# First raw-Bass version of a layer that sums a layernormed phasor convolution and an FP4-quantised gated MLP, hand-synchronised over five engines

A Trainium2 kernel in raw Bass, reviewed for correctness before it was run.

## The reference

~~~python
import numpy as np
import jax
import jax.numpy as jnp
def _softmax(x, axis=-1):
    return jax.nn.softmax(x, axis=axis)
def _gelu(x):
    return jax.nn.gelu(x, approximate=True)
def _silu(x):
    return jax.nn.silu(x)
def _sigmoid(x):
    return jax.nn.sigmoid(x)
def _layernorm(x, axis=-1, eps=1e-05):
    m = jnp.mean(x, axis=axis, keepdims=True)
    v = jnp.var(x, axis=axis, keepdims=True)
    return (x - m) / jnp.sqrt(v + eps)
def _scatter_add(tgt, idx, src, axis=0):
    return tgt.at[idx].add(src)
def _segment_sum(src, seg, n):
    return jax.ops.segment_sum(src, seg, n)
kernel_name = 'mk_prb_d1_jaxref_r8_e799ad'
def setup_inputs(seed: int=0):
    np.random.seed(seed)
    _w = jnp.asarray
    def _L0_attn_setup():
        import jax, jax.numpy as jnp
        import numpy as np
        B, L, D = (4, 512, 128)
        PHAZOR_SCALE_START = 32.0
        PHAZOR_SCALE_END = 2048.0
        key = jax.random.key(seed)
        ks = jax.random.split(key, 7)
        x = jax.random.normal(ks[0], (B, L, D), dtype=jnp.float32)
        phazor_init_re = jax.random.normal(ks[1], (D,), dtype=jnp.float32)
        phazor_init_im = jax.random.normal(ks[2], (D,), dtype=jnp.float32)
        phazor_angle = jax.random.normal(ks[3], (D,), dtype=jnp.float32)
        ln_minus_ln_phazor_abs = jax.random.normal(ks[4], (D,), dtype=jnp.float32)
        last_conv_re = jax.random.normal(ks[5], (D,), dtype=jnp.float32)
        last_conv_im = jax.random.normal(ks[6], (D,), dtype=jnp.float32)
        ln_phazor_scale = jnp.exp(jnp.linspace(np.log(1.0 / PHAZOR_SCALE_START), np.log(1.0 / PHAZOR_SCALE_END), D)).astype(jnp.float32)
        return {'x': x, 'phazor_init_re': phazor_init_re, 'phazor_init_im': phazor_init_im, 'phazor_angle': phazor_angle, 'ln_minus_ln_phazor_abs': ln_minus_ln_phazor_abs, 'last_conv_re': last_conv_re, 'last_conv_im': last_conv_im, 'ln_phazor_scale': ln_phazor_scale}
    _L0_attn_in = _L0_attn_setup()
    def _L0_ffn_setup():
        import jax, jax.numpy as jnp
        import numpy as np
        BLOCK = 16
        _GRID = jnp.array([0.0, 0.5, 1.0, 1.5, 2.0, 3.0, 4.0, 6.0], dtype=jnp.float32)
        _MID = jnp.array([0.25, 0.75, 1.25, 1.75, 2.5, 3.5, 5.0], dtype=jnp.float32)
        def fp4_quant_dequant(x):
            shape = x.shape
            xb = x.reshape(shape[:-1] + (shape[-1] // BLOCK, BLOCK))
            scale = jnp.max(jnp.abs(xb), axis=-1, keepdims=True) / 6.0
            scale = jnp.maximum(scale, jnp.float32(1e-12))
            xn = xb / scale
            idx = jnp.searchsorted(_MID, jnp.abs(xn))
            q = _GRID[idx] * jnp.sign(xn) * scale
            return q.reshape(shape)
        def fp4_linear(x, w):
            xq = fp4_quant_dequant(x)
            wq = fp4_quant_dequant(w)
            return jnp.einsum('bsk,nk->bsn', xq, wq)
        key = jax.random.key(seed)
        k1, k2, k3, k4 = jax.random.split(key, 4)
        H, I = (128, 352)
        x = jax.random.normal(k1, (4, 512, H), dtype=jnp.float32)
        w_gate = jax.random.normal(k2, (I, H), dtype=jnp.float32) * 0.02
        w_up = jax.random.normal(k3, (I, H), dtype=jnp.float32) * 0.02
        w_down = jax.random.normal(k4, (H, I), dtype=jnp.float32) * 0.02
        return {'x': x, 'w_gate': w_gate, 'w_up': w_up, 'w_down': w_down}
    _L0_ffn_in = _L0_ffn_setup()
    _d = {'L0_attn_x': _L0_attn_in['x'], 'L0_attn_phazor_init_re': _L0_attn_in['phazor_init_re'], 'L0_attn_phazor_init_im': _L0_attn_in['phazor_init_im'], 'L0_attn_phazor_angle': _L0_attn_in['phazor_angle'], 'L0_attn_ln_minus_ln_phazor_abs': _L0_attn_in['ln_minus_ln_phazor_abs'], 'L0_attn_last_conv_re': _L0_attn_in['last_conv_re'], 'L0_attn_last_conv_im': _L0_attn_in['last_conv_im'], 'L0_attn_ln_phazor_scale': _L0_attn_in['ln_phazor_scale'], 'L0_ffn_w_gate': _L0_ffn_in['w_gate'], 'L0_ffn_w_up': _L0_ffn_in['w_up'], 'L0_ffn_w_down': _L0_ffn_in['w_down']}
    _x0 = _d['L0_attn_x']
    _d['L0_attn_x'] = jax.random.normal(jax.random.fold_in(jax.random.key(seed), 1), (4, 1024, 128), dtype=_x0.dtype)
    del _x0
    return _d
def reference(L0_attn_x, L0_attn_phazor_init_re, L0_attn_phazor_init_im, L0_attn_phazor_angle, L0_attn_ln_minus_ln_phazor_abs, L0_attn_last_conv_re, L0_attn_last_conv_im, L0_attn_ln_phazor_scale, L0_ffn_w_gate, L0_ffn_w_up, L0_ffn_w_down):
    def _L0_attn_ref(x, phazor_init_re, phazor_init_im, phazor_angle, ln_minus_ln_phazor_abs, last_conv_re, last_conv_im, ln_phazor_scale):
        import jax, jax.numpy as jnp
        import numpy as np
        B, L, D = (4, 512, 128)
        PHAZOR_SCALE_START = 32.0
        PHAZOR_SCALE_END = 2048.0
        b, length, d = x.shape
        dtype = x.dtype
        xc = x.astype(jnp.complex64)
        decay = jnp.exp(ln_minus_ln_phazor_abs)
        phazor = jnp.exp((phazor_angle * 1j - decay) * ln_phazor_scale)
        t = jnp.arange(length, dtype=jnp.float32)[:, None]
        phazor_progression = phazor[None, :] ** t
        phazor_init = phazor_init_re + 1j * phazor_init_im
        filt = phazor_progression * phazor_init[None, :]
        filter_fft = jnp.fft.fft(filt, n=2 * length, axis=0)
        x_fft = jnp.fft.fft(xc, n=2 * length, axis=1)
        conv_filter_x = jnp.fft.ifft(filter_fft[None] * x_fft, axis=1)[:, :length]
        last_conv = (last_conv_re + 1j * last_conv_im)[None, None, :]
        conv_with_past = conv_filter_x + last_conv * phazor_progression[None] * phazor[None, None, :]
        gate = 1.0 - jnp.exp(-decay * ln_phazor_scale)
        y = conv_with_past * gate
        return y.real.astype(dtype)
    def _L0_ffn_ref(x, w_gate, w_up, w_down):
        import jax, jax.numpy as jnp
        import numpy as np
        BLOCK = 16
        _GRID = jnp.array([0.0, 0.5, 1.0, 1.5, 2.0, 3.0, 4.0, 6.0], dtype=jnp.float32)
        _MID = jnp.array([0.25, 0.75, 1.25, 1.75, 2.5, 3.5, 5.0], dtype=jnp.float32)
        def fp4_quant_dequant(x):
            shape = x.shape
            xb = x.reshape(shape[:-1] + (shape[-1] // BLOCK, BLOCK))
            scale = jnp.max(jnp.abs(xb), axis=-1, keepdims=True) / 6.0
            scale = jnp.maximum(scale, jnp.float32(1e-12))
            xn = xb / scale
            idx = jnp.searchsorted(_MID, jnp.abs(xn))
            q = _GRID[idx] * jnp.sign(xn) * scale
            return q.reshape(shape)
        def fp4_linear(x, w):
            xq = fp4_quant_dequant(x)
            wq = fp4_quant_dequant(w)
            return jnp.einsum('bsk,nk->bsn', xq, wq)
        gate = fp4_linear(x, w_gate)
        y = fp4_linear(x, w_up)
        h = jax.nn.silu(gate) * y
        return fp4_linear(h, w_down)
    x = L0_attn_x
    xn = _layernorm(x, axis=-1)
    x = x + _L0_attn_ref(xn, L0_attn_phazor_init_re, L0_attn_phazor_init_im, L0_attn_phazor_angle, L0_attn_ln_minus_ln_phazor_abs, L0_attn_last_conv_re, L0_attn_last_conv_im, L0_attn_ln_phazor_scale) + _L0_ffn_ref(xn, L0_ffn_w_gate, L0_ffn_w_up, L0_ffn_w_down)
    return x
_drawn_inputs = setup_inputs
def setup_inputs(seed=0):
    import zlib
    import numpy as np
    out = dict(_drawn_inputs(seed))
    spreads = {}
    factors = {'L0_attn_last_conv_re': 53.045,
     'L0_attn_last_conv_im': 64.0,
     'L0_ffn_w_gate': 5.634,
     'L0_ffn_w_up': 5.477,
     'L0_ffn_w_down': 5.499,
     'L0_attn_phazor_init_im': 6.199,
     'L0_attn_phazor_angle': 5.148}
    for name, (base, spread) in spreads.items():
        noise = np.random.default_rng([zlib.crc32(name.encode()), seed]).standard_normal(out[name].shape)
        drawn = base * np.exp(spread * noise) if base else spread * noise
        out[name] = jnp.asarray(drawn.astype(out[name].dtype))
    for name, factor in factors.items():
        out[name] = (out[name] * factor).astype(out[name].dtype)
    return out
~~~

## The kernel

A first version; none has passed the check yet.

The kernel computes x plus a complex-phasor long convolution of the layernormed x plus an FP4 fake-quantised SwiGLU MLP of the same input. The convolution is demodulated into two real scans per channel, using sine and cosine tables built once, and is then modulated back. FP4 rounding adds a magnitude-dependent constant so that fp32 addition lands on the grid. Groups of 512 tokens are software-pipelined: the next group's quantisation runs beside the current group's MLP, with double buffers and one semaphore per kind of event.

~~~python
import math
import concourse.bass as bass
from concourse import mybir
from contextlib import ExitStack
def build(nc, x_in, params_in, w_in, out):
    F32, BF16, I32 = mybir.dt.float32, mybir.dt.bfloat16, mybir.dt.int32
    ALU = mybir.AluOpType
    ACT = mybir.ActivationFunctionType
    X_AXIS = mybir.AxisListType.X
    B, L, D = x_in.shape
    P = 128
    I = w_in.shape[1] - 6 * P
    NCH = 3
    ROWS = [min(P, I - P * c) for c in range(NCH)]
    BLK = 16
    TG = 4
    GT = TG * P
    HALVES = L // GT
    NT = B * L // P
    XB = D // BLK
    HB = I // BLK
    WB = w_in.shape[1] // BLK
    PAIR = TG // 2
    TINY = 1e-12
    NUDGE = 1.0 + 2.0 ** -22
    K = 2.0 ** 22
    FLOOR = 1.5 * K
    ROUND = 1.5 * 2.0 ** 23
    x_tiles = x_in.rearrange("b (h j p) d -> (b h) p j d", j=TG, p=P)
    out_tiles = out.rearrange("b (h j p) d -> (b h) p j d", j=TG, p=P)
    ctx = ExitStack()
    with ctx:
        def sb(name, shape, dt=F32):
            return ctx.enter_context(nc.sbuf_tensor(name, shape, dt))
        def ps(name):
            return ctx.enter_context(nc.psum_tensor(name, [P, 512], F32))
        def sem(name):
            return ctx.enter_context(nc.semaphore(name))
        x_all = sb("x_all", [P, NT, D])
        par = sb("par", [P, 7])
        w_raw = sb("w_raw", [P, WB * BLK])
        w_t = sb("w_t", [P, WB * BLK])
        w_big = sb("w_big", [P, WB * BLK], BF16)
        w_amax = sb("w_amax", [P, WB])
        w_scale = sb("w_scale", [P, WB])
        w_inv = sb("w_inv", [P, WB])
        wg_T = sb("wg_T", [P, I])
        wu_T = sb("wu_T", [P, I])
        wd_T = sb("wd_T", [P, NCH, D])
        ident = sb("ident", [P, P])
        steps_i = sb("steps_i", [P, L], I32)
        steps = sb("steps", [P, L])
        turns = sb("turns", [P, L])
        whole = sb("whole", [P, L])
        cos_t = sb("cos_t", [P, L])
        sin_t = sb("sin_t", [P, L])
        in_re = sb("in_re", [P, L])
        in_im = sb("in_im", [P, L])
        out_re = sb("out_re", [P, L])
        out_im = sb("out_im", [P, L])
        vec = sb("vec", [P, 24])
        expo = sb("expo", [P, 1], I32)
        bn = sb("bn", [P, NT, 6])
        mean = sb("mean", [P, NT])
        var = sb("var", [P, NT])
        half = sb("half", [P, NT], I32)
        rstd = sb("rstd", [P, NT])
        tmp = sb("tmp", [P, NT])
        xn = [sb(f"xn{k}", [P, GT]) for k in range(2)]
        xv = [sb(f"xv{k}", [P, GT]) for k in range(2)]
        xbig = [sb(f"xbig{k}", [P, GT], BF16) for k in range(2)]
        xq = [sb(f"xq{k}", [P, GT]) for k in range(2)]
        x_amax = [sb(f"x_amax{k}", [P, TG * XB]) for k in range(2)]
        x_scale = [sb(f"x_scale{k}", [P, TG * XB]) for k in range(2)]
        x_inv = [sb(f"x_inv{k}", [P, TG * XB]) for k in range(2)]
        xn_T = [sb(f"xn_T{k}", [P, GT]) for k in range(2)]
        xq_T = [sb(f"xq_T{k}", [P, GT]) for k in range(2)]
        u_re = [sb(f"u_re{k}", [P, GT]) for k in range(2)]
        u_im = [sb(f"u_im{k}", [P, GT]) for k in range(2)]
        g_re = [sb(f"g_re{k}", [P, GT]) for k in range(2)]
        g_im = [sb(f"g_im{k}", [P, GT]) for k in range(2)]
        y_re = [sb(f"y_re{k}", [P, GT]) for k in range(2)]
        y_im = [sb(f"y_im{k}", [P, GT]) for k in range(2)]
        silu = [sb(f"silu{k}", [P, I]) for k in range(2)]
        h = [sb(f"h{k}", [P, TG, I]) for k in range(2)]
        hv = [sb(f"hv{k}", [P, TG, I]) for k in range(2)]
        hbig = [sb(f"hbig{k}", [P, TG, I], BF16) for k in range(2)]
        ht = [sb(f"ht{k}", [P, PAIR, I]) for k in range(2)]
        hn = [sb(f"hn{k}", [P, TG, I], BF16) for k in range(2)]
        hq = [sb(f"hq{k}", [P, TG, I]) for k in range(2)]
        h_amax = [sb(f"h_amax{k}", [P, TG * HB]) for k in range(2)]
        h_scale = [sb(f"h_scale{k}", [P, TG * HB]) for k in range(2)]
        h_inv = [sb(f"h_inv{k}", [P, TG * HB]) for k in range(2)]
        hq_T = [sb(f"hq_T{k}", [P, NCH * P]) for k in range(2)]
        out_sb = [sb(f"out_sb{k}", [P, GT]) for k in range(2)]
        ps_gate = [ps("ps_gate0"), ps("ps_gate1")]
        ps_up = [ps("ps_up0"), ps("ps_up1")]
        ps_xT = ps("ps_xT")
        ps_hT = [ps("ps_hT0"), ps("ps_hT1")]
        ps_out = ps("ps_out")
        s_par = sem("par_loaded")
        s_w = sem("w_loaded")
        s_x = [sem(f"x_loaded{g}") for g in range(B * HALVES)]
        s_idz = sem("ident_zeroed")
        s_ident = sem("ident_ready")
        s_iota = sem("steps_ready")
        s_decay = sem("decay_ready")
        s_vec = sem("vec_step")
        s_turns = sem("turns_ready")
        s_sin = sem("sin_ready")
        s_tab = sem("table_step")
        s_outtab = sem("out_tables")
        s_wstep = sem("w_quant_step")
        s_wq = sem("w_quantised")
        s_wT = sem("w_transposed")
        s_wTc = sem("w_T_copied")
        s_ln = sem("ln_step")
        s_xn = sem("xn_ready")
        s_xam = sem("x_amax_ready")
        s_xsc = sem("x_scale_ready")
        s_xrc = sem("x_inv_ready")
        s_xv = sem("xv_ready")
        s_xabs = sem("xabs_ready")
        s_xbig = sem("xbig_ready")
        s_xt = sem("xt_ready")
        s_xr = sem("x_rounded")
        s_xq = sem("xq_ready")
        s_xnT = sem("xn_transposed")
        s_xnTc = sem("xn_T_copied")
        s_xqT = sem("xq_transposed")
        s_xqTc = sem("xq_T_copied")
        s_u = sem("u_ready")
        s_g = sem("scans_done")
        s_y = sem("y_parts_ready")
        s_gu = sem("gate_up_done")
        s_silu = sem("silu_done")
        s_h = sem("h_done")
        s_ham = sem("h_amax_ready")
        s_hsc = sem("h_scale_ready")
        s_hrc = sem("h_inv_ready")
        s_hv = sem("hv_ready")
        s_hbig = sem("hbig_ready")
        s_ht = sem("ht_ready")
        s_hn = sem("h_rounded")
        s_hq = sem("hq_ready")
        s_hT = sem("h_transposed")
        s_hTc = sem("h_T_copied")
        s_down = sem("out_tile_summed")
        s_oc = sem("out_copied")
        s_store = [sem("stored0"), sem("stored1")]
        block = ctx.enter_context(nc.Block())
        def blocks(ap):
            return ap.rearrange("p (b e) -> p b e", e=BLK)
        def spread(ap):
            return ap.unsqueeze(2).to_broadcast([ap.shape[0], ap.shape[1], BLK])
        NG = B * HALVES
        V_LR, V_LI = 5, 6
        (V_CR, V_CI, V_ANG, V_LND, V_LASTR, V_LASTI, V_SC) = range(7)
        @block.sync
        def _(sp):
            sp.dma_start(par[:, :], params_in[:, :]).then_inc(s_par, 16)
            sp.dma_start(w_raw[:, :], w_in[:, :]).then_inc(s_w, 16)
            for g in range(NG):
                sp.dma_start(x_all[:, g * TG:(g + 1) * TG, :], x_tiles[g]).then_inc(s_x[g], 16)
            def store(i, k):
                g = i * HALVES + k
                sp.wait_ge(s_oc, g + 1)
                sp.dma_start(out_tiles[bass.ds(g, 1)].rearrange("a p j d -> p (a j) d"),
                             out_sb[k][:, :].rearrange("p (j d) -> p j d", j=TG)).then_inc(s_store[k], 16)
            with sp.Fori(0, B) as i:
                for k in range(HALVES):
                    store(i, k)
            for k in range(HALVES):
                sp.wait_ge(s_store[k], 16 * B)
        @block.gpsimd
        def _(pool):
            pool.iota(steps_i[:, :], pattern=[[1, L]], base=0, channel_multiplier=0).then_inc(s_iota, 1)
            pool.memset(ident[:, :], 0.0).then_inc(s_idz, 1)
            pool.wait_ge(s_idz, 1)
            pool.affine_select(out=ident[:, :], in_=ident[:, :], compare_op=ALU.not_equal, fill=1.0,
                               base=0, pattern=[[-1, P]], channel_multiplier=1).then_inc(s_ident, 1)
            def quant_x(g, k):
                pool.wait_ge(s_xrc, g + 1)
                pool.tensor_tensor(blocks(xv[k][:, :]), blocks(xn[k][:, :]), spread(x_inv[k][:, :]),
                                   ALU.mult).then_inc(s_xv, 1)
            def round_x(g, k):
                pool.wait_ge(s_xbig, g + 1)
                pool.tensor_tensor(xv[k][:, :], xbig[k][:, :], xv[k][:, :], ALU.add).then_inc(s_xt, 1)
                pool.wait_ge(s_xt, g + 1)
                pool.tensor_tensor(xv[k][:, :], xv[k][:, :], xbig[k][:, :], ALU.subtract).then_inc(s_xr, 1)
                pool.wait_ge(s_xr, g + 1)
                pool.wait_ge(s_xsc, g + 1)
                pool.tensor_tensor(blocks(xq[k][:, :]), blocks(xv[k][:, :]), spread(x_scale[k][:, :]),
                                   ALU.mult).then_inc(s_xq, 1)
            def demodulate(g, k):
                t0 = k * GT
                pool.wait_ge(s_xnTc, g + 1)
                pool.tensor_tensor(u_re[k][:, :], xn_T[k][:, :], in_re[:, t0:t0 + GT], ALU.mult).then_inc(s_u, 1)
                pool.tensor_tensor(u_im[k][:, :], xn_T[k][:, :], in_im[:, t0:t0 + GT], ALU.mult).then_inc(s_u, 1)
            def modulate(g, k):
                t0 = k * GT
                pool.wait_ge(s_g, 2 * g + 1)
                pool.tensor_tensor(y_re[k][:, :], g_re[k][:, :], out_re[:, t0:t0 + GT], ALU.mult).then_inc(s_y, 1)
                pool.wait_ge(s_g, 2 * g + 2)
                pool.tensor_tensor(y_im[k][:, :], g_im[k][:, :], out_im[:, t0:t0 + GT], ALU.mult).then_inc(s_y, 1)
            def scale_h(g, k):
                for r in range(2):
                    pool.wait_ge(s_hn, 2 * g + r + 1)
                    pool.tensor_tensor(
                        blocks(hq[k][:, r * PAIR:(r + 1) * PAIR, :].rearrange("p j n -> p (j n)")),
                        blocks(hn[k][:, r * PAIR:(r + 1) * PAIR, :].rearrange("p j n -> p (j n)")),
                        spread(h_scale[k][:, r * PAIR * HB:(r + 1) * PAIR * HB]),
                        ALU.mult).then_inc(s_hq, 1)
            def step(i, k, last):
                g = i * HALVES + k
                if not last:
                    quant_x(g + 1, 1 - k)
                modulate(g, k)
                if not last:
                    round_x(g + 1, 1 - k)
                    demodulate(g + 1, 1 - k)
                scale_h(g, k)
            pool.wait_ge(s_outtab, 1)
            quant_x(0, 0)
            round_x(0, 0)
            demodulate(0, 0)
            with pool.Fori(0, B - 1) as i:
                for k in range(HALVES):
                    step(i, k, False)
            for k in range(HALVES):
                step(B - 1, k, k == HALVES - 1)
        @block.scalar
        def _(act):
            act.wait_ge(s_par, 16)
            act.activation(vec[:, 0:1], par[:, V_LND:V_LND + 1], ACT.Exp).then_inc(s_decay, 1)
            TURN = 2 * math.pi * (1 - 2.0 ** -22)
            act.wait_ge(s_turns, 1)
            act.activation(sin_t[:, :], turns[:, :], ACT.Sin, scale=TURN).then_inc(s_sin, 1)
            act.wait_ge(s_turns, 2)
            act.activation(cos_t[:, :], whole[:, :], ACT.Sin, scale=TURN).then_inc(s_sin, 1)
            for n, (src, dst) in enumerate([(ps_hT[0], wg_T[:, :]), (ps_hT[1], wu_T[:, :]),
                                            (ps_gate[0], wd_T[:, :, :].rearrange("p c n -> p (c n)"))]):
                act.wait_ge(s_wT, n + 1)
                if n < 2:
                    act.copy(dst, src[:, 0:I]).then_inc(s_wTc, 1)
                else:
                    for c in range(NCH):
                        m = act.copy(wd_T[0:ROWS[c], c, :], src[0:ROWS[c], c * P:(c + 1) * P])
                    m.then_inc(s_wTc, 1)
            def abs_x(g, k):
                act.wait_ge(s_xv, g + 1)
                act.activation(xbig[k][:, :], xv[k][:, :], ACT.Abs, scale=K).then_inc(s_xabs, 1)
            def copy_xnT(g, k):
                act.wait_ge(s_xnT, g + 1)
                act.copy(xn_T[k][:, :], ps_xT[:, :]).then_inc(s_xnTc, 1)
            def copy_xqT(g, k):
                act.wait_ge(s_xqT, g + 1)
                act.copy(xq_T[k][:, :], ps_xT[:, :]).then_inc(s_xqTc, 1)
            def silus(g, k, j0, j1):
                for j in range(j0, j1):
                    act.wait_ge(s_gu, TG * g + j + 1)
                    if j >= 2:
                        act.wait_ge(s_h, TG * g + j - 1)
                    act.activation(silu[j % 2][:, :], ps_gate[j % 2][:, 0:I], ACT.Silu).then_inc(s_silu, 1)
            def bigs(g, k, r):
                act.wait_ge(s_hv, 2 * g + r + 1)
                act.activation(hbig[k][:, r * PAIR:(r + 1) * PAIR, :], hv[k][:, r * PAIR:(r + 1) * PAIR, :],
                               ACT.Abs, scale=K).then_inc(s_hbig, 1)
            def copy_hT(g, k):
                for j in range(TG):
                    act.wait_ge(s_hT, TG * g + j + 1)
                    if j >= 2:
                        act.wait_ge(s_down, TG * g + j - 1)
                    act.copy(hq_T[j % 2][:, 0:I], ps_hT[j % 2][:, 0:I]).then_inc(s_hTc, 1)
            def copy_out(g, k, stored):
                act.wait_ge(s_down, TG * (g + 1))
                if stored is not None:
                    act.wait_ge(s_store[k], stored)
                act.copy(out_sb[k][:, :], ps_out[:, :]).then_inc(s_oc, 1)
            def step(i, k, last, stored):
                g = i * HALVES + k
                if not last:
                    copy_xnT(g + 1, 1 - k)
                    abs_x(g + 1, 1 - k)
                silus(g, k, 0, TG)
                bigs(g, k, 0)
                bigs(g, k, 1)
                if not last:
                    copy_xqT(g + 1, 1 - k)
                copy_hT(g, k)
                copy_out(g, k, stored)
            copy_xnT(0, 0)
            abs_x(0, 0)
            copy_xqT(0, 0)
            for k in range(HALVES):
                step(0, k, False, None)
            with act.Fori(1, B - 1) as i:
                for k in range(HALVES):
                    step(i, k, False, 16 * i)
            for k in range(HALVES):
                step(B - 1, k, k == HALVES - 1, 16 * (B - 1))
        @block.tensor
        def _(pe):
            pe.wait_ge(s_ident, 1)
            pe.wait_ge(s_wq, 1)
            for n, dst in ((0, ps_hT[0]), (1, ps_hT[1])):
                for c in range(NCH):
                    w = w_raw[0:ROWS[c], (n * NCH + c) * D:(n * NCH + c + 1) * D]
                    m = pe.transpose(dst[:, c * P:c * P + ROWS[c]], w, ident[0:ROWS[c], 0:ROWS[c]])
                m.then_inc(s_wT, 1)
            for c in range(NCH):
                w = w_raw[:, 2 * NCH * D + c * P:2 * NCH * D + c * P + ROWS[c]]
                m = pe.transpose(ps_gate[0][0:ROWS[c], c * P:(c + 1) * P], w, ident[:, :])
            m.then_inc(s_wT, 1)
            def turn_xn(g, k, first):
                pe.wait_ge(s_xn, g + 1)
                if not first:
                    pe.wait_ge(s_xqTc, g)
                for j in range(TG):
                    m = pe.transpose(ps_xT[:, j * P:(j + 1) * P], xn[k][:, j * D:(j + 1) * D], ident[:, :])
                m.then_inc(s_xnT, 1)
            def turn_xq(g, k):
                pe.wait_ge(s_xq, g + 1)
                pe.wait_ge(s_xnTc, g + 1)
                for j in range(TG):
                    m = pe.transpose(ps_xT[:, j * P:(j + 1) * P], xq[k][:, j * D:(j + 1) * D], ident[:, :])
                m.then_inc(s_xqT, 1)
            def gate_up(g, k, first):
                pe.wait_ge(s_xqTc, g + 1)
                for j in range(TG):
                    if not (first and j < 2):
                        pe.wait_ge(s_h, TG * g + j - 1)
                    xt = xq_T[k][:, j * P:(j + 1) * P]
                    pe.matmul(ps_gate[j % 2][:, 0:I], xt, wg_T[:, :], start=True, stop=True)
                    pe.matmul(ps_up[j % 2][:, 0:I], xt, wu_T[:, :], start=True, stop=True).then_inc(s_gu, 1)
            def turn_h(g, k, j):
                if j % PAIR == 0:
                    pe.wait_ge(s_hq, 2 * g + j // PAIR + 1)
                if j >= 2:
                    pe.wait_ge(s_hTc, TG * g + j - 1)
                for c in range(NCH):
                    m = pe.transpose(ps_hT[j % 2][0:ROWS[c], c * P:(c + 1) * P],
                                     hq[k][:, j, c * P:c * P + ROWS[c]], ident[:, :])
                m.then_inc(s_hT, 1)
            def sum_out(i, g, k, j):
                o = ps_out[:, j * P:(j + 1) * P]
                pe.matmul(o, ident[:, :], x_all[:, bass.ds(g * TG + j, 1), :].rearrange("p a d -> p (a d)"),
                          start=True, stop=False)
                pe.matmul(o, y_re[k][:, j * P:(j + 1) * P], ident[:, :], start=False, stop=False)
                pe.matmul(o, y_im[k][:, j * P:(j + 1) * P], ident[:, :], start=False, stop=False)
                pe.wait_ge(s_hTc, TG * g + j + 1)
                for c in range(NCH):
                    m = pe.matmul(o, hq_T[j % 2][0:ROWS[c], c * P:(c + 1) * P], wd_T[0:ROWS[c], c, :],
                                  start=False, stop=(c == NCH - 1))
                m.then_inc(s_down, 1)
            def step(i, k, first, last):
                g = i * HALVES + k
                if not last:
                    turn_xn(g + 1, 1 - k, False)
                gate_up(g, k, first)
                if not last:
                    turn_xq(g + 1, 1 - k)
                pe.wait_ge(s_y, 2 * g + 2)
                if not first:
                    pe.wait_ge(s_oc, g)
                turn_h(g, k, 0)
                for j in range(TG):
                    if j + 1 < TG:
                        turn_h(g, k, j + 1)
                    sum_out(i, g, k, j)
            turn_xn(0, 0, True)
            turn_xq(0, 0)
            pe.wait_ge(s_wTc, 3)
            for k in range(HALVES):
                step(0, k, k == 0, False)
            with pe.Fori(1, B - 1) as i:
                for k in range(HALVES):
                    step(i, k, False, False)
            for k in range(HALVES):
                step(B - 1, k, False, k == HALVES - 1)
        @block.vector
        def _(dve):
            n_w = [0]
            def w_step(ins):
                n_w[0] += 1
                ins.then_inc(s_wstep, 1)
                dve.wait_ge(s_wstep, n_w[0])
            n_v = [0]
            def v_step(ins):
                n_v[0] += 1
                ins.then_inc(s_vec, 1)
                dve.wait_ge(s_vec, n_v[0])
            def col(n):
                return vec[:, n:n + 1]
            def p(n):
                return par[:, n:n + 1]
            dve.wait_ge(s_par, 16)
            v_step(dve.tensor_tensor(col(1), p(V_ANG), p(V_SC), ALU.mult))
            v_step(dve.tensor_scalar(col(2), col(1), 1.0 / (2 * math.pi), None, ALU.mult))
            dve.wait_ge(s_iota, 1)
            v_step(dve.tensor_copy(steps[:, :], steps_i[:, :]))
            v_step(dve.tensor_scalar(cos_t[:, :], steps[:, :], col(2), None, ALU.mult))
            v_step(dve.tensor_scalar(whole[:, :], cos_t[:, :], ROUND, ROUND, ALU.add, ALU.subtract))
            dve.tensor_tensor(turns[:, :], cos_t[:, :], whole[:, :], ALU.subtract).then_inc(s_turns, 1)
            v_step(dve.tensor_scalar(in_re[:, :], cos_t[:, :], 0.25, None, ALU.add))
            v_step(dve.tensor_scalar(in_im[:, :], in_re[:, :], ROUND, ROUND, ALU.add, ALU.subtract))
            dve.wait_ge(s_turns, 1)
            dve.tensor_tensor(whole[:, :], in_re[:, :], in_im[:, :], ALU.subtract).then_inc(s_turns, 1)
            dve.wait_ge(s_decay, 1)
            v_step(dve.tensor_tensor(col(3), col(0), p(V_SC), ALU.mult))
            v_step(dve.tensor_scalar(col(4), col(3), 87.0, None, ALU.min))
            v_step(dve.tensor_scalar(col(5), col(4), 1.0 / math.log(2.0), ROUND, ALU.mult, ALU.add))
            v_step(dve.tensor_scalar(col(6), col(5), ROUND, None, ALU.subtract))
            LN2_HI = 0.693145751953125
            LN2_LO = math.log(2.0) - LN2_HI
            v_step(dve.scalar_tensor_tensor(col(7), col(6), LN2_HI, col(4), ALU.mult, ALU.subtract))
            v_step(dve.scalar_tensor_tensor(col(8), col(6), LN2_LO, col(7), ALU.mult, ALU.add))
            v_step(dve.tensor_scalar(expo[:, :], col(6), -(2.0 ** 23), 127 * 2.0 ** 23, ALU.mult, ALU.add))
            v_step(dve.tensor_scalar(col(9), col(8), 1.0 / math.factorial(7), 1.0 / math.factorial(6),
                                     ALU.mult, ALU.add))
            for n in range(5, -1, -1):
                v_step(dve.tensor_scalar(col(9), col(9), col(8), 1.0 / math.factorial(n), ALU.mult, ALU.add))
            v_step(dve.tensor_tensor(col(10), col(9), expo[:, :].bitcast(F32), ALU.mult))
            v_step(dve.tensor_scalar(col(11), col(10), -1.0, 1.0, ALU.mult, ALU.add))
            v_step(dve.tensor_scalar(col(12), col(11), -1.0, None, ALU.mult))
            v_step(dve.tensor_scalar(col(13), p(V_CR), -1.0, None, ALU.mult))
            decay, gate, neg_gate, neg_cr = col(10), col(11), col(12), col(13)
            dve.wait_ge(s_w, 16)
            w_step(dve.tensor_reduce(w_amax[:, :], blocks(w_raw[:, :]), X_AXIS, ALU.max,
                                     apply_absolute_value=True))
            w_step(dve.tensor_scalar(w_scale[:, :], w_amax[:, :], NUDGE / 6, TINY, ALU.mult, ALU.max))
            w_step(dve.reciprocal(w_inv[:, :], w_scale[:, :]))
            w_step(dve.tensor_tensor(blocks(w_raw[:, :]), blocks(w_raw[:, :]), spread(w_inv[:, :]), ALU.mult))
            w_step(dve.tensor_scalar(w_scale[:, :], w_amax[:, :], -1.0 / 6, -TINY, ALU.mult, ALU.min))
            w_step(dve.scalar_tensor_tensor(w_t[:, :], w_raw[:, :], -1.0, w_raw[:, :], ALU.mult, ALU.max))
            w_step(dve.tensor_scalar(w_big[:, :], w_t[:, :], 1.5, K, ALU.max, ALU.mult))
            w_step(dve.tensor_tensor(w_t[:, :], w_raw[:, :], w_big[:, :], ALU.add))
            w_step(dve.tensor_tensor(w_t[:, :], w_big[:, :], w_t[:, :], ALU.subtract))
            dve.tensor_tensor(blocks(w_raw[:, :]), blocks(w_t[:, :]), spread(w_scale[:, :]),
                              ALU.mult).then_inc(s_wq, 1)
            n_ln = [0]
            def ln_step(ins):
                n_ln[0] += 1
                ins.then_inc(s_ln, 1)
                dve.wait_ge(s_ln, n_ln[0])
            for g in range(NG):
                dve.wait_ge(s_x[g], 16)
                for t in range(g * TG, (g + 1) * TG):
                    m = dve.bn_stats(bn[:, t, :], x_all[:, t, :])
            ln_step(m)
            ln_step(dve.tensor_tensor(mean[:, :], bn[:, :, 1], bn[:, :, 4], ALU.add))
            ln_step(dve.tensor_tensor(tmp[:, :], bn[:, :, 1], bn[:, :, 4], ALU.subtract))
            ln_step(dve.tensor_scalar(mean[:, :], mean[:, :], 0.5, None, ALU.mult))
            ln_step(dve.tensor_tensor(tmp[:, :], tmp[:, :], tmp[:, :], ALU.mult))
            ln_step(dve.tensor_tensor(var[:, :], bn[:, :, 2], bn[:, :, 5], ALU.add))
            ln_step(dve.tensor_scalar(var[:, :], var[:, :], 1.0 / D, 1e-5, ALU.mult, ALU.add))
            ln_step(dve.scalar_tensor_tensor(var[:, :], tmp[:, :], 0.25, var[:, :], ALU.mult, ALU.add))
            ln_step(dve.tensor_scalar(half[:, :], var[:, :].bitcast(I32), 1, None, ALU.logical_shift_right))
            ln_step(dve.tensor_scalar(rstd[:, :].bitcast(I32), half[:, :], -1.0, float(0x5f3759df),
                                      ALU.mult, ALU.add))
            for _n in range(4):
                ln_step(dve.tensor_tensor(tmp[:, :], rstd[:, :], rstd[:, :], ALU.mult))
                ln_step(dve.scalar_tensor_tensor(tmp[:, :], tmp[:, :], -0.5, var[:, :], ALU.mult, ALU.mult))
                ln_step(dve.scalar_tensor_tensor(rstd[:, :], tmp[:, :], 1.5, rstd[:, :], ALU.add, ALU.mult))
            def norm_x(g, k, first):
                if not first:
                    dve.wait_ge(s_xv, g - 1)
                    dve.wait_ge(s_xnT, g - 1)
                for j in range(TG):
                    t = g * TG + j
                    m = dve.tensor_scalar(xn[k][:, j * D:(j + 1) * D],
                                          x_all[:, bass.ds(t, 1), :].rearrange("p a d -> p (a d)"),
                                          mean[:, bass.ds(t, 1)], rstd[:, bass.ds(t, 1)],
                                          ALU.subtract, ALU.mult)
                m.then_inc(s_xn, 1)
                dve.wait_ge(s_xn, g + 1)
                if not first:
                    dve.wait_ge(s_xq, g - 1)
                dve.tensor_reduce(x_amax[k][:, :], blocks(xn[k][:, :]), X_AXIS, ALU.max,
                                  apply_absolute_value=True).then_inc(s_xam, 1)
                dve.wait_ge(s_xam, g + 1)
                dve.tensor_scalar(x_inv[k][:, :], x_amax[k][:, :], NUDGE / 6, TINY,
                                  ALU.mult, ALU.max).then_inc(s_xsc, 1)
                dve.tensor_scalar(x_scale[k][:, :], x_amax[k][:, :], 1.0 / 6, TINY,
                                  ALU.mult, ALU.max).then_inc(s_xsc, 1)
                dve.wait_ge(s_xsc, 2 * g + 2)
                dve.reciprocal(x_inv[k][:, :], x_inv[k][:, :]).then_inc(s_xrc, 1)
            def big_x(g, k):
                dve.wait_ge(s_xabs, g + 1)
                dve.tensor_scalar(xbig[k][:, :], xbig[k][:, :], FLOOR, None, ALU.max).then_inc(s_xbig, 1)
            def scans(g, k, first):
                dve.wait_ge(s_u, 2 * g + 2)
                if not first:
                    dve.wait_ge(s_y, 2 * g - 2)
                if k > 0:
                    dve.wait_ge(s_g, 2 * g)
                a = decay.to_broadcast([P, GT])
                for state, u, n in ((g_re, u_re, 0), (g_im, u_im, 1)):
                    init = col(16 + n) if k == 0 else state[k - 1][:, GT - 1:GT]
                    dve.tensor_tensor_scan(state[k][:, :], a, u[k][:, :], init,
                                           ALU.mult, ALU.add).then_inc(s_g, 1)
            def products(g, k, j0, j1):
                for j in range(j0, j1):
                    dve.wait_ge(s_silu, TG * g + j + 1)
                    dve.tensor_tensor(h[k][:, j, :], silu[j % 2][:, :], ps_up[j % 2][:, 0:I],
                                      ALU.mult).then_inc(s_h, 1)
            def scale_of_h(g, k, r):
                hb = slice(r * PAIR * HB, (r + 1) * PAIR * HB)
                rows = slice(r * PAIR, (r + 1) * PAIR)
                def flat(t):
                    return blocks(t[:, rows, :].rearrange("p j n -> p (j n)"))
                n = 2 * g + r
                dve.wait_ge(s_h, TG * g + (r + 1) * PAIR)
                dve.tensor_reduce(h_amax[k][:, hb], flat(h[k]), X_AXIS, ALU.max,
                                  apply_absolute_value=True).then_inc(s_ham, 1)
                dve.wait_ge(s_ham, n + 1)
                dve.tensor_scalar(h_inv[k][:, hb], h_amax[k][:, hb], NUDGE / 6, TINY,
                                  ALU.mult, ALU.max).then_inc(s_hsc, 1)
                dve.tensor_scalar(h_scale[k][:, hb], h_amax[k][:, hb], -1.0 / 6, -TINY,
                                  ALU.mult, ALU.min).then_inc(s_hsc, 1)
                dve.wait_ge(s_hsc, 2 * n + 2)
                dve.reciprocal(h_inv[k][:, hb], h_inv[k][:, hb]).then_inc(s_hrc, 1)
                dve.wait_ge(s_hrc, n + 1)
                dve.tensor_tensor(flat(hv[k]), flat(h[k]), spread(h_inv[k][:, hb]), ALU.mult).then_inc(s_hv, 1)
            def round_h(g, k, r):
                rows = slice(r * PAIR, (r + 1) * PAIR)
                n = 2 * g + r
                def flat(t):
                    return t[:, rows, :].rearrange("p j n -> p (j n)")
                dve.wait_ge(s_hbig, n + 1)
                t = ht[r][:, :, :].rearrange("p j n -> p (j n)")
                dve.scalar_tensor_tensor(t, flat(hbig[k]), FLOOR, flat(hv[k]),
                                         ALU.max, ALU.add).then_inc(s_ht, 1)
                dve.wait_ge(s_ht, n + 1)
                dve.scalar_tensor_tensor(flat(hn[k]), flat(hbig[k]), FLOOR, t,
                                         ALU.max, ALU.subtract).then_inc(s_hn, 1)
            def step(i, k, first, last):
                g = i * HALVES + k
                if not last:
                    norm_x(g + 1, 1 - k, first)
                scans(g, k, first or (k == 1 and first is None))
                if not last:
                    big_x(g + 1, 1 - k)
                if not (first or first is None):
                    dve.wait_ge(s_hq, 2 * g - 2)
                products(g, k, 0, PAIR)
                scale_of_h(g, k, 0)
                products(g, k, PAIR, TG)
                scale_of_h(g, k, 1)
                round_h(g, k, 0)
                round_h(g, k, 1)
            norm_x(0, 0, True)
            big_x(0, 0)
            dve.wait_ge(s_sin, 2)
            n_t = [0]
            def t_step(ins):
                n_t[0] += 1
                ins.then_inc(s_tab, 1)
                dve.wait_ge(s_tab, n_t[0])
            t_step(dve.tensor_scalar(steps[:, :], cos_t[:, :], p(V_CR), None, ALU.mult))
            t_step(dve.scalar_tensor_tensor(in_re[:, :], sin_t[:, :], p(V_CI), steps[:, :], ALU.mult, ALU.add))
            t_step(dve.tensor_scalar(turns[:, :], cos_t[:, :], p(V_CI), None, ALU.mult))
            t_step(dve.scalar_tensor_tensor(in_im[:, :], sin_t[:, :], neg_cr, turns[:, :], ALU.mult, ALU.add))
            t_step(dve.tensor_tensor(col(14), p(V_LASTI), sin_t[:, 1:2], ALU.mult))
            t_step(dve.tensor_tensor(col(15), p(V_LASTI), cos_t[:, 1:2], ALU.mult))
            t_step(dve.scalar_tensor_tensor(col(16), cos_t[:, 1:2], p(V_LASTR), col(14), ALU.mult, ALU.subtract))
            t_step(dve.scalar_tensor_tensor(col(17), sin_t[:, 1:2], p(V_LASTR), col(15), ALU.mult, ALU.add))
            t_step(dve.tensor_scalar(out_re[:, :], cos_t[:, :], gate, None, ALU.mult))
            dve.tensor_scalar(out_im[:, :], sin_t[:, :], neg_gate, None, ALU.mult).then_inc(s_outtab, 1)
            step(0, 0, True, False)
            step(0, 1, None, False)
            with dve.Fori(1, B - 1) as i:
                for k in range(HALVES):
                    step(i, k, False, False)
            for k in range(HALVES):
                step(B - 1, k, False, k == HALVES - 1)
def kernel(L0_attn_x, L0_attn_phazor_init_re, L0_attn_phazor_init_im, L0_attn_phazor_angle,
           L0_attn_ln_minus_ln_phazor_abs, L0_attn_last_conv_re, L0_attn_last_conv_im,
           L0_attn_ln_phazor_scale, L0_ffn_w_gate, L0_ffn_w_up, L0_ffn_w_down):
    import numpy as np
    import concourse.bacc as bacc
    from concourse.bass_utils import run_bass_kernel_spmd
    x = np.ascontiguousarray(L0_attn_x)
    params = np.ascontiguousarray(np.stack([np.asarray(a) for a in (
        L0_attn_phazor_init_re, L0_attn_phazor_init_im, L0_attn_phazor_angle,
        L0_attn_ln_minus_ln_phazor_abs, L0_attn_last_conv_re, L0_attn_last_conv_im,
        L0_attn_ln_phazor_scale)], axis=1))
    def chunks(w):
        rows, d = w.shape
        n = -(-rows // 128)
        padded = np.zeros((n * 128, d), w.dtype)
        padded[:rows] = w
        return padded.reshape(n, 128, d).transpose(1, 0, 2).reshape(128, n * d)
    weights = np.ascontiguousarray(np.concatenate(
        [chunks(np.asarray(L0_ffn_w_gate)), chunks(np.asarray(L0_ffn_w_up)), np.asarray(L0_ffn_w_down)], axis=1))
    nc = bacc.Bacc("TRN2", target_bir_lowering=False, num_devices=1)
    F32 = mybir.dt.float32
    ins = {"x_in": x, "params_in": params, "w_in": weights}
    aps = [nc.dram_tensor(name, a.shape, F32, kind="ExternalInput").ap() for name, a in ins.items()]
    o = nc.dram_tensor("out", x.shape, F32, kind="ExternalOutput").ap()
    build(nc, *aps, o)
    r = run_bass_kernel_spmd(nc, [ins], core_ids=[0])
    return r.results[0]["out"]
~~~

## The check

The check is the build for the chip, then a run in the instruction-level simulator with its race detector on. The run must end, and the outputs must be finite and agree with the reference within bounds. The ways it can end:

A. it passes
B. a data race: two accesses to the same memory (SBUF, PSUM or DRAM) that nothing orders, a PSUM bank conflict among them
C. a semaphore race: a wait that different increments can meet, or an increment or clear that is not ordered with a wait and can change what the wait sees
D. deadlock or hang: instructions wait on each other for ever, whether the build finds the cycle, the simulator stops, or the run times out
E. NaN or inf turns up in an output or on the way
F. wrong values: finite, but they differ from the reference by more than the check allows
G. a read of memory that was never written or still holds another tile's data, or an access out of bounds
H. the build refuses the kernel: no space, an operand or instruction that the hardware rules do not allow, or a check of the builder such as low-precision accumulation
I. the chip stops the program with an error

## The review, before the run

**Space and shapes.** `w_in` has 384 + 384 + 352 = 1120 columns, so `I` = 352, `ROWS` = [128, 128, 96], `HB` = 22 and `WB` = 70. SBUF adds up to about 182 KiB per partition, under the roughly 208 KiB that the Trainium skill's SBUF page gives as usable. The eight PSUM tensors take the eight banks. The weight transposes write exactly the columns and rows that ScalarE copies out.

**Numerics.** Adding `FLOOR` = 1.5·2^22 gives a step of 0.5. A bf16 `|v|·K` gives steps of 1 from 2 and 2 from 4. Rounding up into the next binade happens only near a grid point. `NUDGE` breaks ties downward, as the left-sided `searchsorted` does. The negative `h_scale` and `w_scale` undo the reversed subtraction, while x keeps a positive scale. Demodulation, the initial state `last·e^{iθ}` and the gate signs match the reference. Sin arguments stay inside ±π.

**Steady-state semaphores.**
- `pool.wait_ge(s_xsc, g + 1)` is weak, since `s_xsc` rises by two per group. Pool has already waited for `s_xrc` in `quant_x`, and VectorE issues that reciprocal only after `s_xsc` ≥ 2g+2, so `x_scale` is ordered.
- `ps_gate`/`ps_up` reuse waits for `s_h` ≥ 4g+j−1, the product two tiles earlier.
- `ps_xT` alternates behind `s_xnTc` and `s_xqTc`. `ps_out` waits for `s_oc` ≥ g. `out_sb[k]` waits for its own `s_store[k]` at 16·i.
- `h[k]` reuse waits for `s_hq` ≥ 2g−2, which is group g−2 complete. `xn[k]` waits for both `s_xv` and `s_xnT` of group g−2.
- `ps_hT` and `ps_gate[0]`, borrowed for the weights, are released by `pe.wait_ge(s_wTc, 3)`.
- Dependent set-up steps on VectorE pass through `v_step`, `w_step`, `ln_step` or `t_step`. The table rewrites of `in_re` and `turns` are ordered by `s_sin` ≥ 2.

Inside `step` the queues close. VectorE runs `norm_x(g+1)`, `scans(g)`, `big_x(g+1)`. Pool runs `quant_x(g+1)`, `modulate(g)`, `round_x(g+1)`. ScalarE runs `abs_x(g+1)` before `silus(g)`. No cycle appears there.

**Prologue: the place that deserves the least trust.** Each queue is in order, so the first trip was followed by value.

1. VectorE finishes layernorm, runs `norm_x(0, 0, True)` (so `s_xn` = 1 and `s_xrc` = 1) and enters `big_x(0, 0)`. Its first line is `dve.wait_ge(s_xabs, g + 1)`, which needs `s_xabs` ≥ 1.
2. `s_xabs` is raised only by ScalarE's `abs_x`. ScalarE gets past `copy_xnT(0, 0)`, because TensorE can transpose `xn[0]`. It then stops at `act.wait_ge(s_xv, g + 1)`, needing `s_xv` ≥ 1.
3. `s_xv` is raised only by Pool's `quant_x`. Before `quant_x(0, 0)` Pool executes `pool.wait_ge(s_outtab, 1)`.
4. `s_outtab` is raised once, by the `out_im` instruction. VectorE's program places that instruction after `big_x(0, 0)` and after the whole `t_step` table sequence.

So VectorE waits for ScalarE, ScalarE for Pool, and Pool for a later VectorE instruction. All three semaphores stay at 0. TensorE then parks in `turn_xq(0, 0)` on `s_xq`, and SyncE parks on `s_oc`. Nothing depends on timing.

`quant_x` and `round_x` read no table; only `demodulate` and `modulate` do. The `s_outtab` wait belongs just before `demodulate(0, 0)`, or the tables must be built before `big_x(0, 0)`.

**Could something fail earlier?** Before the stall, accesses are ordered by `s_x`, `s_w`, `s_wq`, `s_wT`, `s_iota`, `s_turns` and `s_decay`. No unwritten bytes are read. A build refusal over an argument form remains a small possibility.

Chances: A 1%, B 2%, C 1%, D 91%, E 0.5%, F 0.5%, G 0.5%, H 3%, I 0.5%.

Forecast: D

## The result

The version deadlocked.

~~~text
DeadlockException: Deadlock detected!
simulate(): machine quiescent with 24 timeline(s) still parked — deadlock:
  core 0 I-1176: parked on SemWait { wait: SyncWait { sync_type: semaphore, id: 129, ant_name: Some("xabs_ready"), wait_mode: sem_ge_imm, wait_value: Some(1), wait_reg: None }, receive_overhead_ns: 7 }
  core 0 I-1178: parked on DeviceAcquire { device: Engine { engine: DVE, component: WAIT_STAGE }, role: OTHER, parts: DeviceParts { mask: 65535, mode: 0 } }
  core 0 I-1180: parked on DeviceAcquire { device: Engine { engine: DVE, component: WAIT_STAGE }, role: OTHER, parts: DeviceParts { mask: 65535, mode: 0 } }
  core 0 I-1182: parked on DeviceAcquire { device: Engine { engine: DVE, component: WAIT_STAGE }, role: OTHER, parts: DeviceParts { mask: 65535, mode: 0 } }
  core 0 I-1184: parked on DeviceAcquire { device: Engine { engine: DVE, component: WAIT_STAGE }, role: OTHER, parts: DeviceParts { mask: 65535, mode: 0 } }
  core 0 I-1186: parked on DeviceAcquire { device: Engine { engine: DVE, component: WAIT_STAGE }, role: OTHER, parts: DeviceParts { mask: 65535, mode: 0 } }
  core 0 I-1188: parked on DeviceAcquire { device: Engine { engine: DVE, component: WAIT_STAGE }, role: OTHER, parts: DeviceParts { mask: 65535, mode: 0 } }
  core 0 I-1190: parked on DeviceAcquire { device: Engine { engine: DVE, component: WAIT_STAGE }, role: OTHER, parts: DeviceParts { mask: 65535, mode: 0 } }
  core 0 I-1192: parked on DeviceAcquire { device: Engine { engine: DVE, component: WAIT_STAGE }, role: OTHER, parts: DeviceParts { mask: 65535, mode: 0 } }
  core 0 I-1198: parked on DeviceAcquire { device: Engine { engine: DVE, component: ISSUE_QUEUE }, role: OTHER, parts: DeviceParts { mask: 65535, mode: 0 } }
  core 0 I-1699: parked on SemWait { wait: SyncWait { sync_type: semaphore, id: 155, ant_name: Some("out_copied"), wait_mode: sem_ge_reg, wait_value: None, wait_reg: Some("SP_tmp_69") }, receive_overhead_ns: 0 }
  core 0 I-1743: parked on DeviceAcquire { device: Engine { engine: Activation, component: WAIT_STAGE }, role: OTHER, parts: DeviceParts { mask: 65535, mode: 0 } }
  core 0 I-224: parked on SemWait { wait: SyncWait { sync_type: semaphore, id: 128, ant_name: Some("xv_ready"), wait_mode: sem_ge_imm, wait_value: Some(1), wait_reg: None }, receive_overhead_ns: 8 }
  core 0 I-226: parked on DeviceAcquire { device: Engine { engine: Activation, component: WAIT_STAGE }, role: OTHER, parts: DeviceParts { mask: 65535, mode: 0 } }
  core 0 I-228: parked on DeviceAcquire { device: Engine { eng
~~~

## The repair

A later version passed the same check. Against the failing version:

~~~diff
--- before.py
+++ after.py
@@ -12,6 +12,8 @@
     I = w_in.shape[1] - 6 * P
     NCH = 3
     ROWS = [min(P, I - P * c) for c in range(NCH)]
+    CUT = [min(P * c, I - P) for c in range(NCH)]
+    TWICE = P * (NCH - 1) - CUT[-1]
     BLK = 16
     TG = 4
     GT = TG * P
@@ -114,6 +116,7 @@
         s_wq = sem("w_quantised")
         s_wT = sem("w_transposed")
         s_wTc = sem("w_T_copied")
+        s_wcut = sem("w_overlap_cleared")
         s_ln = sem("ln_step")
         s_xn = sem("xn_ready")
         s_xam = sem("x_amax_ready")
@@ -220,9 +223,11 @@
                     round_x(g + 1, 1 - k)
                     demodulate(g + 1, 1 - k)
                 scale_h(g, k)
-            pool.wait_ge(s_outtab, 1)
             quant_x(0, 0)
             round_x(0, 0)
+            pool.wait_ge(s_wTc, 3)
+            pool.memset(wd_T[0:TWICE, NCH - 1, :], 0.0).then_inc(s_wcut, 1)
+            pool.wait_ge(s_outtab, 1)
             demodulate(0, 0)
             with pool.Fori(0, B - 1) as i:
                 for k in range(HALVES):
@@ -241,12 +246,7 @@
             for n, (src, dst) in enumerate([(ps_hT[0], wg_T[:, :]), (ps_hT[1], wu_T[:, :]),
                                             (ps_gate[0], wd_T[:, :, :].rearrange("p c n -> p (c n)"))]):
                 act.wait_ge(s_wT, n + 1)
-                if n < 2:
-                    act.copy(dst, src[:, 0:I]).then_inc(s_wTc, 1)
-                else:
-                    for c in range(NCH):
-                        m = act.copy(wd_T[0:ROWS[c], c, :], src[0:ROWS[c], c * P:(c + 1) * P])
-                    m.then_inc(s_wTc, 1)
+                act.copy(dst, src[:, 0:dst.shape[1]]).then_inc(s_wTc, 1)
             def abs_x(g, k):
                 act.wait_ge(s_xv, g + 1)
                 act.activation(xbig[k][:, :], xv[k][:, :], ACT.Abs, scale=K).then_inc(s_xabs, 1)
@@ -271,7 +271,7 @@
                     act.wait_ge(s_hT, TG * g + j + 1)
                     if j >= 2:
                         act.wait_ge(s_down, TG * g + j - 1)
-                    act.copy(hq_T[j % 2][:, 0:I], ps_hT[j % 2][:, 0:I]).then_inc(s_hTc, 1)
+                    act.copy(hq_T[j % 2][:, :], ps_hT[j % 2][:, 0:NCH * P]).then_inc(s_hTc, 1)
             def copy_out(g, k, stored):
                 act.wait_ge(s_down, TG * (g + 1))
                 if stored is not None:
@@ -309,8 +309,8 @@
                     m = pe.transpose(dst[:, c * P:c * P + ROWS[c]], w, ident[0:ROWS[c], 0:ROWS[c]])
                 m.then_inc(s_wT, 1)
             for c in range(NCH):
-                w = w_raw[:, 2 * NCH * D + c * P:2 * NCH * D + c * P + ROWS[c]]
-                m = pe.transpose(ps_gate[0][0:ROWS[c], c * P:(c + 1) * P], w, ident[:, :])
+                w = w_raw[:, 2 * NCH * D + CUT[c]:2 * NCH * D + CUT[c] + P]
+                m = pe.transpose(ps_gate[0][:, c * P:(c + 1) * P], w, ident[:, :])
             m.then_inc(s_wT, 1)
             def turn_xn(g, k, first):
                 pe.wait_ge(s_xn, g + 1)
@@ -339,8 +339,8 @@
                 if j >= 2:
                     pe.wait_ge(s_hTc, TG * g + j - 1)
                 for c in range(NCH):
-                    m = pe.transpose(ps_hT[j % 2][0:ROWS[c], c * P:(c + 1) * P],
-                                     hq[k][:, j, c * P:c * P + ROWS[c]], ident[:, :])
+                    m = pe.transpose(ps_hT[j % 2][:, c * P:(c + 1) * P],
+                                     hq[k][:, j, CUT[c]:CUT[c] + P], ident[:, :])
                 m.then_inc(s_hT, 1)
             def sum_out(i, g, k, j):
                 o = ps_out[:, j * P:(j + 1) * P]
@@ -350,7 +350,7 @@
                 pe.matmul(o, y_im[k][:, j * P:(j + 1) * P], ident[:, :], start=False, stop=False)
                 pe.wait_ge(s_hTc, TG * g + j + 1)
                 for c in range(NCH):
-                    m = pe.matmul(o, hq_T[j % 2][0:ROWS[c], c * P:(c + 1) * P], wd_T[0:ROWS[c], c, :],
+                    m = pe.matmul(o, hq_T[j % 2][:, c * P:(c + 1) * P], wd_T[:, c, :],
                                   start=False, stop=(c == NCH - 1))
                 m.then_inc(s_down, 1)
             def step(i, k, first, last):
@@ -370,7 +370,7 @@
                     sum_out(i, g, k, j)
             turn_xn(0, 0, True)
             turn_xq(0, 0)
-            pe.wait_ge(s_wTc, 3)
+            pe.wait_ge(s_wcut, 1)
             for k in range(HALVES):
                 step(0, k, k == 0, False)
             with pe.Fori(1, B - 1) as i:
~~~

## Which parts matter

Each of these was run through the same check:

- only the part of the repair at lines 15 to 15 (from `BLK = 16`) of the failing version: deadlocked, as before
- only the part of the repair at lines 244 to 249 (from `if n < 2:`) of the failing version: read memory that it had not written, or went out of bounds ("RuntimeError: Attempt to read data for psum tensor ps_gate0 (id: 1) accessed memory that's partially uninitialized")
- the repair without its part at lines 244 to 249 (from `if n < 2:`) of the failing version: read memory that it had not written, or went out of bounds ("RuntimeError: Attempt to read data for sbuf tensor wd_T (id: 16) accessed memory that's partially uninitialized")
- the repair without its part at lines 274 to 313 (from `act.copy(hq_T[j % 2][:, 0:I], ps_hT[j % 2][:, 0:I]).then_inc(s_hTc, 1)`) of the failing version: read memory that it had not written, or went out of bounds ("RuntimeError: Attempt to read data for psum tensor ps_gate0 (id: 1) accessed memory that's partially uninitialized")
- the repair without its part at lines 342 to 343 (from `m = pe.transpose(ps_hT[j % 2][0:ROWS[c], c * P:(c + 1) * P],`) of the failing version: read memory that it had not written, or went out of bounds ("RuntimeError: Attempt to read data for psum tensor ps_hT0 (id: 6) accessed memory that's partially uninitialized")
- the repair without its part at lines 353 to 373 (from `m = pe.matmul(o, hq_T[j % 2][0:ROWS[c], c * P:(c + 1) * P], wd_T[0:ROW`) of the failing version: gave wrong values ("output 0 (4, 1024, 128): relative error 2.711e-01 (under 2e-2 is asked for); farthest at (0, 322, 81): 1.0205341577529907 for -10.586087226867676")

## Why

**The fault.** It is a cycle of three in-order queues in the prologue.

- VectorE: `big_x(0, 0)` stands before the `t_step` table sequence. Its first line is `dve.wait_ge(s_xabs, g + 1)`. The only increment of `s_outtab`, on the `out_im` instruction, comes later in the same queue.
- ScalarE: in `abs_x(0, 0)`, `act.wait_ge(s_xv, g + 1)` stands before the activation that increments `s_xabs`.
- Pool: `pool.wait_ge(s_outtab, 1)` stands before `quant_x(0, 0)`, whose `tensor_tensor` increments `s_xv`.

With g = 0, VectorE waits for ScalarE, ScalarE for Pool, and Pool for an instruction VectorE has not reached. `s_xabs`, `s_xv` and `s_outtab` all stay at 0.

The printed message agrees. One wait is parked on "xabs_ready" at value 1 with DVE instructions queued behind it, and one on "xv_ready" at value 1. The second has Activation instructions queued behind it, so it is the wait in ScalarE's `abs_x` and not the one on `s_xv` in VectorE's `norm_x`. In `big_x` and `abs_x` value 1 means g = 0. The "out_copied" wait is SyncE's store, a consequence. The message is cut off, so Pool's wait on `s_outtab` is read from the code.

**What removes it.** The repair moves `pool.wait_ge(s_outtab, 1)` below `quant_x(0, 0)` and `round_x(0, 0)`. Those two read `xn`, `x_inv`, `xbig`, `xv` and `x_scale`, and no table. `demodulate` reads `in_re` and `in_im` and still follows the wait, as does `modulate`. This is a cure, not a silencing.

The move alone was not run. Three partial repairs that keep it got past the stall:
- Without lines 244 to 249, the run failed on `wd_T`, which is read only in `sum_out`.
- Without lines 342 to 343, it failed on `ps_hT0`. By the code this is `copy_hT`, reading columns 352 to 383 of rows 96 to 127, which nothing has written.
- Without lines 353 to 373, it ended with wrong values.

The `CUT`/`TWICE` definitions alone still deadlocked. The two failures on `ps_gate0` happen at ScalarE's third weight copy, before the stall, so they say nothing about the cycle.

**The rest of the repair** has nothing to do with the deadlock. It answers a second fault that the stall hid. `copy_hT` copies columns 0 to 351 (`0:I`), but the third chunk occupies columns 256 to 383, one column per token. Columns 352 to 383 of `hq_T`, tokens 96 to 127 of that chunk, are never written. `sum_out` reads them through `hq_T[j % 2][0:ROWS[c], c * P:(c + 1) * P]`. The failing version with only the wait moved should therefore fail there as an unwritten read (not run).

The repair copies all 384 columns. That requires every row of the third chunk to be written, so the chunk becomes 128 hidden columns starting at `CUT[2]` = 224. Columns 224 to 255 then appear twice (`TWICE` = 32). The memset of `wd_T[0:TWICE, NCH - 1, :]` cancels the duplicate, and `s_wcut` orders it before the matmuls. These pieces depend on each other. With the old matmul rows, rows 0 to 95 now mean hidden columns 224 to 319, so 320 to 351 are dropped. That fits the relative error of 2.711e-01.

**Not settled.** Whether moving the wait and widening only the `copy_hT` slice to the chunk's 384 columns, with rows 0 to 95 for the last chunk, would pass was not run.

## On a chip

The deadlock would hang a chip too, since the waits are in the program and no timing can satisfy them; the Trainium skill's page on debugging hangs lists an unsatisfiable set of semaphore waits as a cause of kernel hangs. The hidden second fault would feed whatever bytes lay in `hq_T` columns 352 to 383 into the sums; this rests on the code, and nothing shown ran on a chip.

## The review in hindsight

The forecast was right. The deciding step was following the first trip by value through all three queues: `s_outtab` is raised by an instruction "after `big_x(0, 0)` and after the whole `t_step` table sequence", while Pool asks for it before `quant_x(0, 0)`. The suggested place for the wait, "just before `demodulate(0, 0)`", is where the repair put it.

There is a real gap behind the stall. Under space and shapes the review checked the weight transposes against their copies, but did not make the same comparison for the activations. It limited "No unwritten bytes are read" to the time before the stall and never checked `copy_hT` afterwards.

The code shows the mismatch by counting. `act.copy(hq_T[j % 2][:, 0:I], ps_hT[j % 2][:, 0:I])` writes 352 columns, 0 to 351, while the matmul's third slice runs to column 383. For `wg_T` and `wu_T`, `0:I` is right because the free dimension holds hidden columns. In `hq_T` the free dimension holds three blocks of 128 tokens, and the short 96 lies on the partitions. So, by the code, the suggested move of the wait would not have been a complete repair.

## What to carry to other kernels

In a hand-synchronised pipeline, write out each queue's prologue in code order and follow the first trip by value. A wait for late set-up work, placed before an early producer that does not need that work, can close a cycle through the engine doing the set-up. After finding a stall, keep reviewing the code behind it, because the stall can hide later faults. For a short last chunk, check on which axis the shortness lies before and after each transpose, and compare the columns copied with the columns read.
